# A change to a kernel

A Trainium2 kernel in raw Bass. Each change is traced through the code before it is run; then its result is given, and at the end why.

## The inputs

The reference program's inputs, by name, type and shape:

~~~text
x: float32 [32, 128, 128]
ctx_1024: float32 [32, 128, 128]
g_xattn: float32 [4]
g_ffn: float32 [4]
L0_xattn_Wq: float32 [128, 128]
L0_xattn_bq: float32 [128]
L0_xattn_Wk: float32 [128, 32]
L0_xattn_bk: float32 [32]
L0_xattn_Wv: float32 [128, 32]
L0_xattn_bv: float32 [32]
L0_xattn_Wo: float32 [128, 128]
L0_xattn_bo: float32 [128]
L0_ffn_Wr: float32 [128, 8]
L0_ffn_router_bias: float32 [8]
L0_ffn_Wg: float32 [4, 128, 64]
L0_ffn_Wu: float32 [4, 128, 64]
L0_ffn_Wd: float32 [4, 64, 128]
L0_ffn_conv_w: float32 [4, 1, 128]
L0_ffn_conv_b: float32 [128]
L1_xattn_Wq: float32 [128, 128]
L1_xattn_Wk: float32 [128, 128]
L1_xattn_Wv: float32 [128, 128]
L1_ffn_w1: float32 [512, 128]
L1_ffn_conv_w: float32 [512, 1, 3]
L1_ffn_conv_b: float32 [512]
L1_ffn_w2: float32 [128, 512]
L2_xattn_Wq: float32 [128, 128]
L2_xattn_bq: float32 [128]
L2_xattn_Wk: float32 [128, 128]
L2_xattn_bk: float32 [128]
L2_xattn_Wv: float32 [128, 128]
L2_xattn_bv: float32 [128]
L2_ffn_Wg: float32 [128, 128]
L2_ffn_bg: float32 [128]
L2_ffn_We: float32 [8, 128, 128]
L2_ffn_be: float32 [8, 128]
L3_xattn_ln_gamma: float32 [128]
L3_xattn_ln_beta: float32 [128]
L3_xattn_w_q: float32 [128, 1024]
L3_xattn_w_kv: float32 [128, 2048]
L3_xattn_w_out: float32 [1024, 128]
L3_xattn_b_out: float32 [128]
L3_xattn_gate: float32 [1]
L3_ffn_keys: float32 [16, 128]
L3_ffn_w1: float32 [16, 512, 128]
L3_ffn_b1: float32 [16, 512]
L3_ffn_w2: float32 [16, 128, 512]
L3_ffn_b2: float32 [16, 128]
L3_ffn_rw: float32 [16, 128]
L3_ffn_rb: float32 [16]
~~~

## The kernel

This version passes the check below. Parts that the changes do not touch are left out, as marked.

~~~python
from contextlib import ExitStack
import concourse.bass as bass
from concourse import mybir
F32 = mybir.dt.float32
BF16 = mybir.dt.bfloat16
U32 = mybir.dt.uint32
I32 = mybir.dt.int32
ACT = mybir.ActivationFunctionType
ALU = mybir.AluOpType
AX = mybir.AxisListType.X
P = 128
B = 32
CB = 4
NC = B // CB
W = CB * P
HEADS = 16
# ... lines 17 to 35 left out
E3, H3, TOP3 = 16, 512, 4
K3 = H3 // P
EL3 = 4
TOKENS = B * P
REGION = TOKENS + P
ROW3 = P + 1
UNUSED = E3 * REGION
# ... lines 43 to 45 left out
NT = -(-(TOKENS * TOP3 // P + E3 - 1) // SLOTS3) * SLOTS3
GROUPS3 = NT // SLOTS3
PREFILLED_F0 = 6
SC = CB * TOP3
NOWHERE = float(1 << 22)
EPS = 1e-5
ROUND = 1.5 * 2.0 ** 23
MASKED = -1e30
ARENA = 31000
# ... lines 55 to 60 left out
PAIRS = 2 * CB
class Steps:
    def __init__(self, eng, sem):
        self.eng, self.sem, self.base, self.off, self.k, self.at = eng, sem, 0, 0, 0, None
    def loop(self, per):
        self.base, self.off, self.per = self.base + self.k, 0, per
# ... lines 67 to 72 left out
        self.base, self.off, self.k = self.base + self.per * n, 0, 0
# ... lines 74 to 83 left out
    def held(self, ins, mark):
        self(ins)
        self.eng.sem_inc(mark, 1)
# ... lines 87 to 94 left out
def flamingo(nc, a, out):
    ctx = ExitStack()
    with ctx:
        def sb(name, shape, dt=F32):
            return ctx.enter_context(nc.sbuf_tensor(name, shape, dt))
        sems = {}
        def sem(name):
            if name not in sems:
                sems[name] = ctx.enter_context(nc.semaphore(name))
            return sems[name]
        bank = [ctx.enter_context(nc.psum_tensor(f"bank{i}", [P, W], F32)) for i in range(8)]
# ... lines 106 to 112 left out
        ident = sb("ident", [P, P])
        ident16 = sb("ident16", [P, P], BF16)
        ones = sb("ones", [P, P])
        iota8 = sb("iota8", [P, E3])
        round3 = sb("round_constant", [P, 1])
        earlier = sb("earlier", [P, P])
        gates = sb("gates", [P, 9])
        gate3 = sb("gate3", [P, 1])
        graw = sb("graw", [P, 9])
        stats = sb("stats", [P, CB, 6])
        mv = sb("mv", [P, CB, 2])
        ve = sb("ve", [P, CB])
        mhalf = sb("mhalf", [P, CB])
        rstd = sb("rstd", [P, CB])
# ... lines 127 to 136 left out
        tmp = sb("tmp", [P, CB, P])
        tmp2 = sb("tmp2", [P, CB, P])
        arena = sb("arena", [P, ARENA])
        used = [0]
        def fresh():
            used[0] = 0
        def ar(shape, dt=F32):
            n = 1
            for s in shape[1:]:
                n *= s
            words = n if dt != BF16 else (n + 1) // 2
            v = arena[0:shape[0], used[0]:used[0] + words]
            used[0] += words
            assert used[0] <= ARENA
            v = v if dt == F32 else v.bitcast(dt)
            if len(shape) == 3:
                v = v.rearrange("p (a b) -> p a b", a=shape[1])
            if len(shape) == 4:
                v = v.rearrange("p (a b c) -> p a b c", a=shape[1], b=shape[2])
# ... lines 156 to 161 stand in the diff
        bq0row, bq0 = sb("bq0row", [P, P]), sb("bq0", [P, CB * HEADS, D0])
        bk0g, bv0g, bkv0 = sb("bk0g", [P, 4 * D0]), sb("bv0g", [P, 4 * D0]), sb("bkv0", [P, KV0])
        wr0, rb0 = sb("wr0", [P, R0]), sb("rb0", [P, R0])
# ... lines 165 to 178 left out
        wv3, wo3, bo3 = sb("wv3", [P, HEADS * D3]), sb("wo3", [P, 8, P]), sb("bo3", [P, P])
        wr3, rb3 = sb("wr3", [P, E3]), sb("rb3", [P, E3])
# ... lines 181 to 199 left out
        used[0] = LATE
# ... lines 201 to 258 left out
        rows3 = ar([P, SC, ROW3])
        rowsu3 = arena[:, used[0] - SC * ROW3:used[0]].bitcast(U32).rearrange("p (q d) -> p q d", q=SC)
        lg3 = ar([P, CB, E3])
        x23, es3 = ar([P, CB]), ar([P, CB])
        top3, idx3, idf3 = ar([P, CB, 8]), ar([P, CB, 8], U32), ar([P, CB, TOP3])
        ex3 = ar([P, CB, TOP3])
        wt3 = ar([P, B * TOP3])
        oh3, dst3 = ar([P, SC, E3]), ar([P, CB, E3])
        ohs3 = ar([P, CB, E3])
        to3, goes3 = ar([P, SC]), ar([P, SC])
        di3 = ar([P, SC], U32)
        run3, first3 = ar([P, E3]), ar([P, E3])
        xr3 = tmp2
# ... lines 272 to 293 stand in the diff
            return (flat_wv3 if q < SC // 2 else flat_wo3)[:, q % (SC // 2), :]
        sent = nc.dram_tensor("dispatched_rows", (UNUSED + P, ROW3), F32, kind="Internal").ap()
        sent_out = nc.dram_tensor("expert_outputs", (TOP3 * TOKENS, P), F32, kind="Internal").ap()
# ... lines 297 to 337 left out
        s_xdone = sem("x_done")
# ... lines 339 to 343 left out
        def stage_start(eng, s):
            eng.wait_ge(s_xdone, NC * s + 1)
# ... lines 346 to 353 left out
        STAGE = {n: i for i, n in enumerate(("A0", "F0", "A1", "F1", "A2", "F2", "A3", "F3"))}
        n_loads, n_first = len(SETUP_LOADS), len(FIRST_LOADS)
        @block.sync
        def _(sp):
# ... lines 358 to 382 left out
            for st, before in (("A1", 0), ("A2", NC)):
                for p in range(2):
                    if st == "A1":
                        sp.wait_ge(sem("A0_slice"), (NC - 2 + p) * kA0 + 2)
                    else:
                        sp.wait_ge(sem("A12_v"), before - 1 + p)
                    load_context(p, p)
                if st == "A1":
                    sp.dma_start(sent[UNUSED:UNUSED + P, :], padf3[:, :]).then_inc(sem("F3_prefilled"), 16)
# ... lines 392 to 394 left out
                with sp.Fori(0, NC // 2 - 1) as i:
                    for p in range(2):
                        sp.wait_ge(sem("A12_v"), i * 2 + (p + 1 + before))
                        load_context(i * 2 + (p + 2), p)
            for p in range(2):
                sp.wait_ge(sem("A12_v"), 2 * NC - 1 + p)
                load_context(p, p)
            with sp.Fori(0, NC // 2 - 1) as i:
# ... lines 403 to 413 stand in the diff
            def load_tile(i, s):
                at = sp.value_load(tab3[0:1, 1, bass.ds(i, 1)], min_val=0, max_val=UNUSED)
                sp.dma_start(xt3[:, s, :], sent[bass.ds(at, P), :]).then_inc(sem(f"F3_tiles_loaded{s // GROUP3}"), 16)
            for s in range(SLOTS3):
                load_tile(s, s)
            with sp.Fori(1, GROUPS3) as g:
                for s in range(SLOTS3):
                    if s % GROUP3 == 0:
                        sp.wait_ge(sem(f"F3_scattered{s // GROUP3}"), g * (16 * GROUP3))
                    load_tile(g * SLOTS3 + s, s)
            for half in range(SLOTS3 // GROUP3):
                sp.wait_ge(sem(f"F3_scattered{half}"), GROUPS3 * GROUP3 * 16)
            s_out = sem("out_stored")
            for c in range(NC):
                sp.dma_start(combined[:, c, :, :, :].rearrange("t j k d -> t j (k d)"),
                             sent_out[c * W * TOP3:(c + 1) * W * TOP3, :].rearrange("(j t k) d -> t j (k d)", t=P, k=TOP3))\
                    .then_inc(sem(f"F3_outputs_loaded{c}"), 16)
            with sp.Fori(0, NC) as c:
                sp.wait_ge(s_xdone, c + (NC * STAGE["F3"] + 2))
                sp.dma_start(out.rearrange("b t d -> t b d")[:, bass.ds(c * CB, CB), :], x[:, bass.ds(c * CB, CB), :]).then_inc(s_out, 16)
            sp.wait_ge(s_out, 16 * NC)
        @block.gpsimd
        def _(pl):
# ... lines 437 to 442 stand in the diff
                                  pattern=[[-1, P]], channel_multiplier=1))
            pl.tensor_copy(ident16[:, :], ident[:, :])
            pl.memset(ones[:, :], 1.0)
# ... lines 446 to 450 left out
            step(pl.affine_select(out=causal[:, :], in_=causal[:, :], compare_op=ALU.is_ge, fill=MASKED, base=0,
                                  pattern=[[1, P]], channel_multiplier=-1))
            step(pl.memset(earlier[:, :], 1.0))
            step(pl.affine_select(out=earlier[:, :], in_=earlier[:, :], compare_op=ALU.is_gt, fill=0.0, base=0,
                                  pattern=[[1, P]], channel_multiplier=-1))
            pl.iota(iota8[:, :], pattern=[[1, E3]], base=0, channel_multiplier=0, allow_small_or_imprecise_dtypes=True).then_inc(s_const, 1)
            def power(st, n):
                pl.wait_ge(s_var, n + (1 + VAR0[st]))
                pl.tensor_tensor(rstd[:, :], ve[:, :], mhalf[:, :], ALU.pow).then_inc(s_rstd, 1)
# ... lines 460 to 466 left out
            def split(c, p, more):
# ... lines 468 to 471 left out
                of = lambda t, like: t.unsqueeze(2).to_broadcast(list(like.shape))
# ... lines 473 to 556 left out
            step(pl.affine_select(out=bemask2[:, :], in_=bemask2[:, :], compare_op=ALU.is_ge, fill=0.0, base=0,
                                  pattern=[[-E2, 3]], channel_multiplier=1))
            step(pl.affine_select(out=bemask2[:, :], in_=bemask2[:, :], compare_op=ALU.is_ge, fill=0.0, base=E2 - 1,
                                  pattern=[[E2, 3]], channel_multiplier=-1))
# ... lines 561 to 564 left out
            pl.tensor_copy(select2[:, :, :], ident16[0:E2, 0:E2].unsqueeze(2).to_broadcast([E2, E2, P])).then_inc(sem("F2_constants"), 1)
# ... lines 566 to 568 left out
            pl.iota(goes3[:, :].rearrange("p (j k) -> p j k", j=CB), pattern=[[P * TOP3, CB], [1, TOP3]], base=0, channel_multiplier=TOP3,
                    allow_small_or_imprecise_dtypes=True)
            pl.iota(first3[:, :], pattern=[[REGION, E3]], base=0, channel_multiplier=0, allow_small_or_imprecise_dtypes=True)\
                .then_inc(sem("F3_constants"), 1)
            pl.sem_inc(sem("F3_rows_free"), 1)
            def inverse_deviation(c):
                pl.wait_ge(sem("F3_variance"), c + 1)
                pl.tensor_tensor(rstd[:, :], ve[:, :], mhalf[:, :], ALU.pow).then_inc(sem("F3_inverse_deviation"), 1)
            def rows_complete(c):
# ... lines 578 to 594 stand in the diff
                for w in range(3):
                    pl.wait_ge(sem("A3_scores"), c * (2 * PAIRS) + (4 * PAIRS + 2 * w + 1))
                    pl.sem_inc(s_held, 1)
                    send(range((w + 1) * SENT3, (w + 2) * SENT3))
                inverse_deviation(c + 1)
                send(range(4 * SENT3, SC))
                if ahead:
                    power("A3", c * 2 + 8)
# ... lines 603 to 605 left out
            for n in range(6):
                power("A3", n)
            pl.wait_ge(sem("F3_prefilled"), 16 * (E3 + 1))
            inverse_deviation(0)
            power("A3", 6)
            power("A3", 7)
            with pl.Fori(0, NC - 4) as c:
# ... lines 613 to 624 stand in the diff
                    pl.sem_inc(s_held, 1)
                    pl.indirect_dma_start(sent_out, bass.IndirectOffsetOnAxis(xtu3[:, s, P:P + 1], 0), yt3[:, s, :], None,
                                          bounds_check=TOP3 * TOKENS - 1, oob_is_err=False).then_inc(sem(f"F3_scattered{s // GROUP3}"), 16)
        @block.tensor
        def _(pe):
            pe.wait_ge(s_const, 1)
            pe.wait_ge(s_first, 16 * n_first)
            def setup():
# ... lines 633 to 635 left out
                nc.tensor.matmul(bank[6][:, 0:2], ones[:, :], part[:, :], start=True, stop=True)
                nc.tensor.matmul(bank[6][:, 2:2 + E3], ones[:, :], keysq[:, :], start=True, stop=True).then_inc(s_setup, 1)
                pe.wait_ge(s_setup, SUMS_READ)
            def transpose_x(st, c):
                pe.wait_ge(s_xn, c + (1 + XN0[st]))
# ... lines 641 to 662 stand in the diff
                def piece(c, p, s, first=False):
                    A = slice_bank(s, first)
# ... lines 665 to 758 left out
            def heads3():
                def piece(c, p, s, first=False):
# ... lines 761 to 776 left out
                    else:
                        j, half = divmod(s - 1 - HEADS, 2)
# ... lines 779 to 781 left out
                def scores(c, p, w):
                    j, half = divmod(w, 2)
# ... lines 784 to 792 left out
                                last.then_inc(sem("A3_scores"), 1)
                def probs_T(c, w):
                    for side in range(2):
                        pe.wait_ge(sem("A3_normal"), c * (2 * PAIRS) + (2 * w + side + 1))
# ... lines 797 to 799 left out
                        last.then_inc(sem("A3_pT_full"), 1)
                def values(c, p, w):
                    j, half = divmod(w % PAIRS, 2)
                    pe.wait_ge(sem("A3_pT"), c * (2 * PAIRS) + (2 * w + 2))
                    reach(pe, "A3_oT", c, PAIRS, w)
                    for i in range(HQ):
                        for side in range(2):
                            last = nc.tensor.matmul(bank[4][D3 * side:D3 * side + D3, i * P:i * P + P], v3[p][:, j, 2 * HQ * half + 2 * i + side, :],
                                                    pT3(w, side)[:, i, :], start=True, stop=True)
                    last.then_inc(sem("A3_pv"), 1)
                def project(c, j):
                    if j == 0:
                        pe.wait_ge(s_xdone, c + (NC * STAGE["A3"] + 1))
# ... lines 813 to 818 stand in the diff
                    last.then_inc(sem("A3_y"), 1)
                def body(c, p, more, first=False, live=True):
                    for w in range(PAIRS if live else DRAIN3):
# ... lines 822 to 826 left out
                        if w % 2 == 0 and (not first and w < 4):
                            project(c - 1, (w - 4) % PAIRS // 2)
# ... lines 829 to 831 left out
                            probs_T(c, w - 1)
                        if (live and w >= 2) or (not first and w < 2):
# ... lines 834 to 841 stand in the diff
                with pe.Fori(0, NC // 2 - 2) as i:
                    for p in range(2):
# ... lines 844 to 894 left out
            def single(st):
# ... lines 896 to 907 left out
                def projected(c, p, first=False):
                    if not first:
                        pe.wait_ge(sem("A12_v_sb"), c + before - 1)
                    at = bank[1 + 3 * p]
# ... lines 912 to 922 left out
                def scores(c, first=False):
# ... lines 924 to 930 left out
                    for j in range(CB):
                        js = slice(j * P, j * P + P)
# ... lines 933 to 941 left out
                def pv(c, p):
# ... lines 943 to 946 left out
                    src = pr[:, p] if st == "A1" else pT[:, 0]
# ... lines 948 to 1040 left out
            def chosen(c):
# ... lines 1042 to 1086 left out
            f2(NC - 1, 1, False)
            back(NC - 1)
            stage_start(pe, STAGE["A3"])
# ... lines 1090 to 1096 stand in the diff
            def up(n, s):
                pe.wait_ge(sem("F3_tile_xT"), n + 1)
                pe.wait_ge(sem("F3_tile_weights"), n + 1)
# ... lines 1100 to 1125 left out
            for i, c in enumerate(MIXED3):
                pe.wait_ge(sem(f"F3_outputs_loaded{c}"), 16)
                pe.wait_ge(sem("F3_diagonals"), i + 1)
                if i >= 2:
                    pe.wait_ge(s_xdone, NC * STAGE["F3"] + 2 + MIXED3[i - 2])
# ... lines 1131 to 1136 left out
        def _(act):
            copy = lambda o, i: nc.scalar.activation(o, i, ACT.Copy)
            aff = lambda o, i, s, b: nc.scalar.activation(o, i, ACT.Identity, bias=b, scale=s)
            exp = lambda o, i: nc.scalar.activation(o, i, ACT.Exp)
            s_held = sem("held")
# ... lines 1142 to 1158 stand in the diff
                    A = slice_bank(s, first)
                    A16 = A[:, :].bitcast(BF16)
                    act.wait_ge(sem("A0_slice"), c * kA + (s + 1))
                    gone = sem("A0_slice_gone")
                    if s == 0:
                        copy(xnT[:, :], A[:, :]).then_inc(sem("A0_xnT"), 1)
# ... lines 1165 to 1167 left out
                    if s < 3:
                        if s == 1:
                            copy(kvraw0[:, :, :], A[:, 0:CB * KV0].rearrange("p (j d) -> p j d", j=CB)).then_inc(sem("A0_raw"), 1)
# ... lines 1171 to 1176 left out
                    if s == 3:
                        for q in range(2):
                            half = slice(q * (P // 2), (q + 1) * (P // 2))
# ... lines 1180 to 1225 left out
            def heads3():
                def piece(c, p, s, first=False):
# ... lines 1228 to 1237 left out
                    else:
                        j, half = divmod(s - 1 - HEADS, 2)
# ... lines 1240 to 1253 left out
                def probs_T(c, w, side):
                    act.wait_ge(sem("A3_pT_full"), c * (2 * PAIRS) + (2 * w + side + 1))
                    reach(act, "A3_pv", c, PAIRS, w - 1)
                    copy(pT3(w, side), b4(2 + side)).then_inc(sem("A3_pT"), 1)
                def body(c, p, more, first=False, live=True):
                    for w in range(PAIRS if live else DRAIN3):
# ... lines 1260 to 1264 left out
                                piece(c + 1, 1 - p, s)
                        for side in range(2):
                            if (live and w >= 1) or (not first and w < 1):
# ... lines 1268 to 1275 stand in the diff
                    piece(0, 0, s, first=True)
                body(0, 0, True, True)
                with act.Fori(0, NC // 2 - 2) as i:
# ... lines 1279 to 1288 left out
            def f0(c):
                act.wait_ge(sem("F0_xT"), c + 1)
                copy(xnT[:, :], bank[0][:, :]).then_inc(sem("F0_xnT"), 1)
                copy(cin0[:, :, TAPS0 - 1:TAPS0 - 1 + P], b4(0)).then_inc(sem("F0_conv_in"), 1)
# ... lines 1293 to 1449 left out
                    f2(i * 2 + (p + 1), 1 - p, True)
            f2(NC - 1, 1, False)
            stage_start(act, STAGE["A3"])
# ... lines 1453 to 1459 stand in the diff
                for q in range(SC):
                    at = MIXED3[i] * SC + q
                    last = nc.scalar.activation(diagonal(i, q), ident[:, :], ACT.Copy, scale=wt3[:, at:at + 1])
# ... lines 1463 to 1465 left out
            def tile_T(n, s):
                act.wait_ge(sem("F3_tile_T"), n + 1)
                copy(xnT[:, (s % 4) * P:(s % 4) * P + P], bank[6 + s % 2][:, 0:P]).then_inc(sem("F3_tile_xT"), 1)
# ... lines 1469 to 1488 left out
        def _(dve):
            v = nc.vector
            step = Steps(dve, sem("vector_steps"))
            s_held = sem("held")
# ... lines 1493 to 1500 left out
            def setup():
# ... lines 1502 to 1512 left out
                step(v.tensor_tensor(rb3[:, :], rb3[:, :], bank[6][:, 2:2 + E3], ALU.subtract))
                dve.sem_inc(s_setup, 1)
                for t, (src, wsc, wq) in enumerate(((w1n[:, :], wsc1, w1q[:, :]),
                                                    (w2n[:, :, :].rearrange("p k d -> p (k d)"), wsc2, w2q[:, :, :].rearrange("p k d -> p (k d)")))):
                    step(v.reciprocal(rs[:, t:t + 1], wsc[:, :]))
                    step(v.tensor_scalar(wabs[:, t, :], src, rs[:, t:t + 1], ROUND, ALU.mult, ALU.add))
                    step(v.tensor_scalar(wabs[:, t, :], wabs[:, t, :], ROUND, 1.0, ALU.subtract, ALU.min))
# ... lines 1520 to 1530 stand in the diff
                v.tensor_scalar(ve[:, :].unsqueeze(2), mv[:, :, 1:2], EPS, None, ALU.add).then_inc(s_var, 1)
            def norm_apply(st, c, src, n=None, ready=True, free=None):
                dve.wait_ge(s_rstd, (c if n is None else n) + (1 + VAR0[st]))
                if free is not None:
                    dve.wait_ge(*free)
                for j in range(CB):
                    last = v.tensor_scalar(xn[:, j, :], src[:, j, :], mv[:, j, 0:1], rstd[:, j:j + 1], ALU.subtract, ALU.mult)
# ... lines 1538 to 1541 left out
            def xc(c):
                return x[:, bass.ds(c * CB, CB), :]
            def less_max(src, dst, slot, st):
# ... lines 1545 to 1605 stand in the diff
                    dve.wait_ge(sem("A0_scores"), n0 + (u + 1))
                    if not (first and u < 4):
                        dve.wait_ge(sem("A0_pT_full"), n0 + (u - 3))
                    less_max(b4(u % 2), ex[:, u % 4, :, :], u % 2, "A0")
                def normal(c, u):
# ... lines 1611 to 1617 left out
                    v.tensor_tensor(on0[:, j % 2, :].rearrange("p (q i d) -> p q i d", q=QUARTERS, d=D0), o[:, :, :, 0:D0],
                                    sums0.to_broadcast([P, QUARTERS, HQ, D0]), ALU.mult).then_inc(sem("A0_normal"), 1)
# ... lines 1620 to 1669 left out
            def heads3():
                def maxima(c, w):
                    for side in range(2):
                        dve.wait_ge(sem("A3_scores"), c * (2 * PAIRS) + (2 * w + side + 1))
# ... lines 1674 to 1678 left out
                def values(c, w):
                    j, half = divmod(w % PAIRS, 2)
                    dve.wait_ge(sem("A3_pv"), c * PAIRS + (w + 1))
                    if half == 0:
                        reach(dve, "A3_y", c, CB, w // 2 - 1)
                    v.tensor_copy(oT3[:, j % 2, HQ * half:HQ * half + HQ, :], b4(4)).then_inc(sem("A3_oT"), 1)
                def front(c, k):
# ... lines 1686 to 1688 left out
                    if k == 1:
                        norm_apply("A3", c, xc(c), n=c * 2, ready=False, free=(sem("A3_xnT"), c) if not isinstance(c, int) or c else None)
                    if k == 2:
                        norm_stats(xn)
                        norm_var("A3")
                    if k == 3:
                        norm_apply("A3", c, xn, n=c * 2 + 1)
                def residual(c):
# ... lines 1697 to 1710 stand in the diff
                            front(c + 2, w - 3)
                        if (live and w >= 2) or (not first and w < 2):
                            values(c, w - 2)
                        if live:
                            normal(c, w, 1)
                dve.wait_ge(sem("F3_constants"), 1)
                step(v.tensor_copy(run3[:, :], first3[:, :]))
# ... lines 1718 to 2014 left out
            f2(NC - 1, 1, False, False)
            residual2(NC - 1, 1)
# ... lines 2017 to 2043 stand in the diff
            dve.wait_ge(sem("F3_weights_loaded"), 16 * 2 * (E3 // EL3))
            dve.wait_ge(sem("F3_b2_loaded"), 16)
            dve.sem_inc(sem("F3_down"), 3)
            dve.sem_inc(sem("F3_output"), 2)
            def weights(n, s):
                e = dve.value_load(tab3[0:1, 0, bass.ds(n, 1)], min_val=0, max_val=E3 - 1)
                if not isinstance(n, int) or n >= 4:
# ... lines 2051 to 2116 left out
~~~

## The check

Each version is built for the chip and then run in the instruction-level simulator with its race detector on. The run must end, and the outputs must be finite and agree with the reference within bounds. A version can fail by a data race, a semaphore race, a deadlock, NaN or inf, wrong values, a read of memory that it has not written, or a refusal by the build. The simulator fills memory that was never written with NaN and refuses most reads of bytes that still belong to an earlier tile. The race detector takes semaphore waits and drains, with what follows from them, as order. Queue order serves between TensorE's matmuls and transposes, except in the row-tile case below; on another engine it does not order a compute instruction's write after an earlier compute instruction's read, whatever the distance. It also counts as data races, when nothing orders them, two engines on one PSUM bank and 32-partition quadrant, reads included; two matmuls from different row tiles of one tiling mode into one bank and quadrant; and two Pool instructions in which different Q7 cores both read or both write the same 16 partitions, the cores being counted from each operand's start partition. A wait on an engine's compute instruction covers its earlier compute instructions. Most reads of SBUF or PSUM bytes last written under another tensor's name are refused, padding included.

## Change 1, to the kernel above

~~~diff
--- before.py
+++ after.py
@@ -156,6 +156,8 @@
             return v
         padf3 = sb("padf3", [P, ROW3])
         padu3 = padf3[:, :].bitcast(U32)
+        iota3 = sb("iota3", [E3, NT])
+        lastdi3 = sb("last_places", [P, SC], U32)
         wq0, wkv0 = sb("wq0", [P, P]), sb("wkv0", [P, 2, 4 * D0])
         wkvs0 = sb("wkvs0", [P, KV0])
         wo0, bo0 = sb("wo0", [P, P]), sb("bo0", [P, P])
@@ -272,22 +274,33 @@
         xrT3 = we2[:, 0:W]
         fresh()
         w1T3, w2T3 = ar([P, E3, H3]), ar([P, E3, H3])
+        last3 = ar([P, SC, ROW3])
+        lastu3 = arena[:, used[0] - SC * ROW3:used[0]].bitcast(U32).rearrange("p (q d) -> p q d", q=SC)
         combined = arena[:, 0:NC * TOP3 * W].rearrange("p (c j k d) -> p c j k d", c=NC, k=TOP3, j=CB)
         w1c3, w2c3, b1c3 = ar([P, 4, H3]), ar([P, 4, H3]), ar([P, 4, K3])
-        cum3 = ar([P, 2, E3])
-        cnt3, tl3 = ar([P, E3], I32), ar([P, E3])
+        cnt3, tl3, tlf3 = ar([E3, E3], I32), ar([E3, E3]), ar([E3, E3])
+        tiles3, before3, step3 = ar([E3, 1]), ar([E3, 1]), ar([E3, P])
+        rank3, until3 = ar([E3, NT]), ar([E3, NT])
         tabf3, tab3 = ar([1, 2, NT]), ar([1, 2, NT], I32)
-        iota3 = ar([1, NT])
         at = used[0]
         xt3 = ar([P, SLOTS3, ROW3])
         xtu3 = arena[:, at:used[0]].bitcast(U32).rearrange("p (s d) -> p s d", s=SLOTS3)
         yt3 = ar([P, SLOTS3, P])
-        until3 = arena[0:1, at:at + NT * E3].rearrange("p (i e) -> p i e", i=NT)
         b2c3 = tmp
         b2b3 = att[:, 0:2].rearrange("p a s j t -> p (a s j t)")
         h3 = att[:, 2].rearrange("p s k t -> p s (k t)")
         flat_wqk3 = wqk3[:, :, :].rearrange("p a (q t) -> p (a q) t", t=P)
         flat_wv3, flat_wo3 = wv3[:, :].rearrange("p (q t) -> p q t", t=P), wo3[:, :, :]
+        ALL = tuple(range(CB))
+        HALVES = ((0, 1), (2, 3))
+        def route_bank(c, half):
+            if half is not None:
+                return bank[6 - half]
+            return bank[5 if isinstance(c, int) and c == NC - 2 else 7]
+        def rows_of(half):
+            return (rows3, rowsu3, di3) if half is None else (last3, lastu3, lastdi3)
+        def qs_of(js):
+            return slice(js[0] * TOP3, (js[-1] + 1) * TOP3)
         def diagonal(i, q):
             if i % 2 == 0:
                 return flat_wqk3[:, q, :]
@@ -403,11 +416,14 @@
                 for p in range(2):
                     sp.wait_ge(sem("A3_slice"), i * (2 * SLICES3) + (p + 1) * SLICES3)
                     load_context(i * 2 + (p + 2), p)
-            stage_start(sp, STAGE["F3"])
             s_w = sem("F3_weights_loaded")
+            sp.wait_ge(sem("A3_scores"), (NC - 1) * (2 * PAIRS))
             for e in range(0, E3, EL3):
                 sp.dma_start(w1T3[:, e:e + EL3, :], a["L3_ffn_w1"][:, e:e + EL3, :]).then_inc(s_w, 16)
+            sp.wait_ge(sem("A3_scores"), NC * (2 * PAIRS))
+            for e in range(0, E3, EL3):
                 sp.dma_start(w2T3[:, e:e + EL3, :], a["L3_ffn_w2"][:, e:e + EL3, :]).then_inc(s_w, 16)
+            sp.wait_ge(sem("A3_pT_full"), NC * (2 * PAIRS))
             sp.dma_start(b2b3[:, :], rows(a["L3_ffn_b2"].rearrange("e d -> (e d)"))).then_inc(sem("F3_b2_loaded"), 16)
             sp.wait_ge(sem("F3_table"), 1)
             sp.wait_ge(sem("F3_dispatched"), 16 * SC * NC)
@@ -437,6 +453,7 @@
             step = Steps(pl, sem("pool_steps"))
             s_held = sem("held")
             step(pl.memset(wd0[:, :, :], 0.0))
+            pl.iota(iota3[:, :], pattern=[[1, NT]], base=0, channel_multiplier=0, allow_small_or_imprecise_dtypes=True)
             pl.memset(rstd[:, :], 0.0).then_inc(s_zero, 1)
             step(pl.memset(ident[:, :], 0.0))
             step(pl.affine_select(out=ident[:, :], in_=ident[:, :], compare_op=ALU.not_equal, fill=1.0, base=0,
@@ -578,17 +595,14 @@
                 pl.wait_ge(sem("F3_rows_copied"), c + 2)
                 pl.wait_ge(sem("F3_rows_ready"), c + 1)
                 pl.sem_inc(s_held, 1)
-            def send(qs):
+            def send(qs, half=None):
+                held, _, places = rows_of(half)
                 for q in qs:
-                    pl.indirect_dma_start(sent, bass.IndirectOffsetOnAxis(di3[:, q:q + 1], 0), rows3[:, q, :], None)\
+                    pl.indirect_dma_start(sent, bass.IndirectOffsetOnAxis(places[:, q:q + 1], 0), held[:, q, :], None)\
                         .then_inc(sem("F3_dispatched"), 16)
             def rows_sent(c):
                 pl.wait_ge(sem("F3_dispatched"), c * (16 * SC) + 16 * SC)
                 pl.sem_inc(sem("F3_rows_free"), 1)
-            def dispatch(c):
-                rows_complete(c)
-                send(range(SC))
-                rows_sent(c)
             def dispatch_beside(c, ahead):
                 rows_complete(c)
                 send(range(SENT3))
@@ -613,12 +627,14 @@
                 dispatch_beside(c, True)
             for c in (NC - 4, NC - 3):
                 dispatch_beside(c, False)
-            dispatch(NC - 2)
-            stage_start(pl, STAGE["F3"])
-            pl.iota(iota3[:, :], pattern=[[1, NT]], base=0, channel_multiplier=0, allow_small_or_imprecise_dtypes=True)\
-                .then_inc(sem("F3_constants"), 1)
+            rows_complete(NC - 2)
+            send(range(SC // 4))
             inverse_deviation(NC - 1)
-            dispatch(NC - 1)
+            send(range(SC // 4, SC))
+            inverse_deviation(NC)
+            for half in range(2):
+                rows_complete(NC - 1 + half)
+                send(range(half * SC // 2, (half + 1) * SC // 2), half)
             with pl.Fori(0, GROUPS3) as g:
                 for s in range(SLOTS3):
                     pl.wait_ge(sem("F3_output"), g * SLOTS3 + (s + 3))
@@ -641,22 +657,24 @@
                 for j in range(CB):
                     last = nc.tensor.transpose(bank[0][:, j * P:j * P + P], xn[:, j, :], ident[:, :])
                 return last
-            def routing(c, u):
+            def routing(c, u, half=None):
+                js, at = ALL if half is None else HALVES[half], route_bank(c, half)
+                n = len(js) * E3
                 if u == 8:
                     pe.wait_ge(sem("F3_normalised"), c + 1)
-                    for j in range(CB):
-                        last = nc.tensor.transpose(bank[7][:, j * P:j * P + P], xr3[:, j, :], ident[:, :])
+                    for j in js:
+                        last = nc.tensor.transpose(at[:, j * P:j * P + P], xr3[:, j, :], ident[:, :])
                     last.then_inc(sem("F3_routing"), 1)
                 if u == 9:
                     pe.wait_ge(sem("F3_xnT"), c + 1)
-                    for j in range(CB):
-                        last = nc.tensor.matmul(bank[7][:, 2 * P + j * E3:2 * P + j * E3 + E3], xrT3[:, j * P:j * P + P], wr3[:, :], start=True, stop=True)
+                    for i, j in enumerate(js):
+                        last = nc.tensor.matmul(at[:, 2 * P + i * E3:2 * P + i * E3 + E3], xrT3[:, j * P:j * P + P], wr3[:, :], start=True, stop=True)
                     last.then_inc(sem("F3_routing"), 1)
                 if u == 12:
                     pe.wait_ge(sem("F3_chosen"), c + 1)
-                    chosen = ohs3[:, :, :].rearrange("p j e -> p (j e)")
-                    nc.tensor.matmul(bank[7][:, 2 * P:2 * P + CB * E3], earlier[:, :], chosen, start=True, stop=True)
-                    nc.tensor.matmul(bank[7][:, 2 * P + CB * E3:2 * P + 2 * CB * E3], ones[:, :], chosen, start=True, stop=True)\
+                    chosen = ohs3[:, js[0]:js[-1] + 1, :].rearrange("p j e -> p (j e)")
+                    nc.tensor.matmul(at[:, 2 * P:2 * P + n], earlier[:, :], chosen, start=True, stop=True)
+                    nc.tensor.matmul(at[:, 2 * P + n:2 * P + 2 * n], ones[:, :], chosen, start=True, stop=True)\
                         .then_inc(sem("F3_routing"), 1)
             def heads0():
                 kA = len(SLICES0)
@@ -813,6 +831,8 @@
                         reach(pe, "F3_xnT", c, 1, 0)
                     if j == 2:
                         reach(pe, "F3_rows_ready", c, 1, 0)
+                        if isinstance(c, int) and c == NC - 1:
+                            pe.wait_ge(sem("A3_half_read"), 1)
                     pe.wait_ge(sem("A3_oT"), c * PAIRS + (2 * j + 2))
                     for k in range(8):
                         last = nc.tensor.matmul(bank[7][:, j * P:j * P + P], oT3[:, j % 2, k, :], wo3[:, k, :], start=(k == 0), stop=(k == 7))
@@ -834,8 +854,12 @@
                             values(c, p if w >= 2 else 1 - p, w - 2)
                         for s in mine[1:]:
                             piece(c + 1, 1 - p, s)
-                        if live and not first and w in (3, 4, 6):
+                        if live and not first and more and w in (3, 4, 6):
                             routing(c - 1, {3: 8, 4: 9, 6: 12}[w])
+                        if live and not more and w in (3, 4, 5):
+                            routing(c - 1, {3: 8, 4: 9, 5: 12}[w])
+                        if not live:
+                            routing(c - 1, {0: 8, 1: 9, 2: 12}[w], 0)
                 for s in range(SLICES3):
                     piece(0, 0, s, first=True)
                 body(0, 0, True, True)
@@ -1090,7 +1114,12 @@
             heads3()
             stage_start(pe, STAGE["F3"])
             for u in (8, 9, 12):
-                routing(NC - 1, u)
+                routing(NC, u, 1)
+            pe.wait_ge(sem("F3_tiles_counted"), 1)
+            nc.tensor.matmul(bank[5][:, 0:1], earlier[0:E3, :], tiles3[:, :], start=True, stop=True).then_inc(sem("F3_tiles_before"), 1)
+            pe.wait_ge(sem("F3_tiles_reached"), 1)
+            nc.tensor.matmul(bank[4][:, 0:NT], ones[0:E3, :], until3[:, :], start=True, stop=True)
+            nc.tensor.matmul(bank[4][:, NT:2 * NT], step3[:, :], until3[:, :], start=True, stop=True).then_inc(sem("F3_tile_sums"), 1)
             def tile_T(turn, s):
                 pe.wait_ge(sem(f"F3_tiles_loaded{s % SLOTS3 // GROUP3}"), turn * (16 * GROUP3) + 16 * GROUP3)
                 nc.tensor.transpose(bank[6 + s % 2][:, 0:P], xt3[:, s % SLOTS3, 0:P], ident[:, :]).then_inc(sem("F3_tile_T"), 1)
@@ -1142,17 +1171,24 @@
             def setup():
                 act.wait_ge(s_load, 16 * n_loads)
                 nc.scalar.activation(gates[:, :], graw[:, :], ACT.Tanh).then_inc(s_setup, 1)
-            def routing(c, u):
+            def routing(c, u, half=None):
+                js = ALL if half is None else HALVES[half]
+                n, of = len(js), slice(js[0], js[-1] + 1)
                 if u == 8:
                     act.wait_ge(sem("F3_routing"), c * 3 + 1)
-                    copy(xrT3, bank[7][:, :]).then_inc(sem("F3_xnT"), 1)
+                    at = slice(js[0] * P, (js[-1] + 1) * P)
+                    copy(xrT3[:, at], route_bank(c, half)[:, at]).then_inc(sem("F3_xnT"), 1)
                 if u == 9:
-                    act.wait_ge(sem("F3_rows_free"), c + 1)
-                    copy(rows3[:, :, 0:P].rearrange("p (j k) d -> p j k d", j=CB), xr3[:, :, :].unsqueeze(2).to_broadcast([P, CB, TOP3, P]))\
-                        .then_inc(sem("F3_rows_copied"), 1)
+                    if half is None:
+                        act.wait_ge(sem("F3_rows_free"), c + 1)
+                    else:
+                        act.wait_ge(sem("F3_normalised"), c + 1)
+                        act.wait_ge(sem("A3_pv"), (NC - 1) * PAIRS)
+                    copy(rows_of(half)[0][:, qs_of(js), 0:P].rearrange("p (j k) d -> p j k d", j=n),
+                         xr3[:, of, :].unsqueeze(2).to_broadcast([P, n, TOP3, P])).then_inc(sem("F3_rows_copied"), 1)
                 if u == 10:
                     act.wait_ge(sem("F3_less_max"), c + 1)
-                    exp(ex3[:, :, :], top3[:, :, 0:TOP3]).then_inc(sem("F3_exp"), 1)
+                    exp(ex3[:, of, :], top3[:, of, 0:TOP3]).then_inc(sem("F3_exp"), 1)
             def heads0():
                 kA = len(SLICES0)
                 def piece(c, p, s, first=False):
@@ -1268,8 +1304,14 @@
                                 probs_T(c, w - 1, side)
                             for s in mine[2 + side:3 + side]:
                                 piece(c + 1, 1 - p, s)
-                        if live and not first and w in (3, 5, 6):
+                        if live and not first and more and w in (3, 5, 6):
                             routing(c - 1, {3: 8, 5: 9, 6: 10}[w])
+                        if live and not more:
+                            for u in {3: (8,), 5: (9, 10)}.get(w, ()):
+                                routing(c - 1, u)
+                        if not live:
+                            for u in {0: (8,), 1: (9,), 2: (10,)}[w]:
+                                routing(c - 1, u, 0)
                 act.sem_inc(sem("A3_slice_gone"), 1)
                 act.sem_inc(sem("F3_rows_copied"), 1)
                 for s in range(SLICES3):
@@ -1453,7 +1495,7 @@
             heads3()
             stage_start(act, STAGE["F3"])
             for u in (8, 9, 10):
-                routing(NC - 1, u)
+                routing(NC, u, 1)
             def diagonals(i):
                 if i >= 2:
                     act.wait_ge(sem("F3_mixed"), i - 1)
@@ -1520,11 +1562,11 @@
                     step(v.tensor_scalar(wq, wabs[:, t, :], -1.0, None, ALU.max))
                     step(v.tensor_scalar(wsc[:, :], wsc[:, :], 1.0 / 127, None, ALU.mult))
                 dve.sem_inc(s_setup, 1)
-            def norm_stats(src):
-                for j in range(CB):
+            def norm_stats(src, js=range(CB)):
+                for j in js:
                     last = v.bn_stats(stats[:, j, :], src[:, j, :])
                 step.held(last, s_held)
-                for j in range(CB):
+                for j in js:
                     last = v.bn_aggr(mv[:, j, :], stats[:, j, :])
                 step(last)
             def norm_var(st):
@@ -1545,61 +1587,71 @@
                 step(v.tensor_reduce(nm[:, slot, :], src, AX, ALU.max))
                 v.tensor_tensor(dst, src, nm[:, slot, :].unsqueeze(2).to_broadcast([P, CB, P]), ALU.subtract)\
                     .then_inc(sem(st + "_less_max"), 1)
-            def routing(c, u):
+            def routing(c, u, half=None):
+                js = ALL if half is None else HALVES[half]
+                n, of, qs = len(js), slice(js[0], js[-1] + 1), qs_of(js)
+                at, (_, tags, places) = route_bank(c, half), rows_of(half)
+                chunk = c if half is None else NC - 1
                 if u == 6:
-                    dve.wait_ge(s_xdone, c + (NC * STAGE["A3"] + 2))
-                    dve.sem_inc(s_held, 1)
-                    norm_stats(xc(c))
-                    v.tensor_scalar(ve[:, :].unsqueeze(2), mv[:, :, 1:2], EPS, None, ALU.add).then_inc(sem("F3_variance"), 1)
+                    if half != 0:
+                        dve.wait_ge(s_xdone, chunk + (NC * STAGE["A3"] + 2))
+                        dve.sem_inc(s_held, 1)
+                    norm_stats(xc(chunk), js)
+                    v.tensor_scalar(ve[:, of].unsqueeze(2), mv[:, of, 1:2], EPS, None, ALU.add).then_inc(sem("F3_variance"), 1)
                 if u == 7:
                     dve.wait_ge(sem("F3_inverse_deviation"), c + 1)
                     dve.wait_ge(sem("F3_rows_copied"), c + 1)
-                    for j in range(CB):
-                        last = v.tensor_scalar(xr3[:, j, :], xc(c)[:, j, :], mv[:, j, 0:1], rstd[:, j:j + 1], ALU.subtract, ALU.mult)
+                    for j in js:
+                        last = v.tensor_scalar(xr3[:, j, :], xc(chunk)[:, j, :], mv[:, j, 0:1], rstd[:, j:j + 1], ALU.subtract, ALU.mult)
                     last.then_inc(sem("F3_normalised"), 1)
                 if u == 8:
                     dve.wait_ge(sem("F3_normalised"), c + 1)
                     dve.sem_inc(s_held, 1)
-                    step(v.tensor_tensor(tmp[:, :, :], xr3[:, :, :], xr3[:, :, :], ALU.mult))
-                    step(v.tensor_reduce(x23[:, :], tmp[:, :, :], AX, ALU.add))
+                    step(v.tensor_tensor(tmp[:, of, :], xr3[:, of, :], xr3[:, of, :], ALU.mult))
+                    step(v.tensor_reduce(x23[:, of], tmp[:, of, :], AX, ALU.add))
                 if u == 9:
                     dve.wait_ge(sem("F3_routing"), c * 3 + 2)
-                    lgp = bank[7][:, 2 * P:2 * P + CB * E3].rearrange("p (j e) -> p j e", j=CB)
-                    step(v.tensor_tensor(lg3[:, :, :], lgp, rb3[:, :].unsqueeze(1).to_broadcast([P, CB, E3]), ALU.add))
-                    step.held(v.tensor_tensor(lg3[:, :, :], lg3[:, :, :], x23[:, :].unsqueeze(2).to_broadcast([P, CB, E3]), ALU.subtract), s_held)
-                    for j in range(CB):
+                    lgp = at[:, 2 * P:2 * P + n * E3].rearrange("p (j e) -> p j e", j=n)
+                    step(v.tensor_tensor(lg3[:, of, :], lgp, rb3[:, :].unsqueeze(1).to_broadcast([P, n, E3]), ALU.add))
+                    step.held(v.tensor_tensor(lg3[:, of, :], lg3[:, of, :], x23[:, of].unsqueeze(2).to_broadcast([P, n, E3]), ALU.subtract), s_held)
+                    for j in js:
                         last = v.max(top3[:, j, :], lg3[:, j, :])
                     step.held(last, s_held)
-                    for j in range(CB):
+                    for j in js:
                         last = v.max_index(idx3[:, j, :], top3[:, j, :], lg3[:, j, :])
                     step(last)
                 if u == 10:
-                    dve.wait_ge(sem("F3_rows_free"), c + 1)
-                    step(v.tensor_copy(rowsu3[:, :, P:P + 1], goes3[:, :].unsqueeze(2)))
-                    v.tensor_scalar(goes3[:, :], goes3[:, :], float(W * TOP3), None, ALU.add)
-                    v.tensor_copy(idf3[:, :, :], idx3[:, :, 0:TOP3])
-                    step(v.tensor_copy(es3[:, :].unsqueeze(2), top3[:, :, 0:1]))
-                    v.tensor_tensor(top3[:, :, 0:TOP3], top3[:, :, 0:TOP3], es3[:, :].unsqueeze(2).to_broadcast([P, CB, TOP3]), ALU.subtract)\
+                    if half is None:
+                        dve.wait_ge(sem("F3_rows_free"), c + 1)
+                    else:
+                        dve.wait_ge(sem("A3_pv"), (NC - 1) * PAIRS)
+                    step(v.tensor_copy(tags[:, qs, P:P + 1], goes3[:, qs].unsqueeze(2)))
+                    if half is None:
+                        v.tensor_scalar(goes3[:, :], goes3[:, :], float(W * TOP3), None, ALU.add)
+                    v.tensor_copy(idf3[:, of, :], idx3[:, of, 0:TOP3])
+                    step(v.tensor_copy(es3[:, of].unsqueeze(2), top3[:, of, 0:1]))
+                    v.tensor_tensor(top3[:, of, 0:TOP3], top3[:, of, 0:TOP3], es3[:, of].unsqueeze(2).to_broadcast([P, n, TOP3]), ALU.subtract)\
                         .then_inc(sem("F3_less_max"), 1)
-                    step(v.tensor_tensor(oh3[:, :, :], iota8[:, :].unsqueeze(1).to_broadcast([P, SC, E3]),
-                                         idf3[:, :, :].rearrange("p j k -> p (j k)").unsqueeze(2).to_broadcast([P, SC, E3]), ALU.is_equal))
-                    v.tensor_reduce(ohs3[:, :, :], oh3[:, :, :].rearrange("p (j k) e -> p j e k", j=CB), AX, ALU.add).then_inc(sem("F3_chosen"), 1)
+                    step(v.tensor_tensor(oh3[:, qs, :], iota8[:, :].unsqueeze(1).to_broadcast([P, n * TOP3, E3]),
+                                         idf3[:, of, :].rearrange("p j k -> p (j k)").unsqueeze(2).to_broadcast([P, n * TOP3, E3]), ALU.is_equal))
+                    v.tensor_reduce(ohs3[:, of, :], oh3[:, qs, :].rearrange("p (j k) e -> p j e k", j=n), AX, ALU.add).then_inc(sem("F3_chosen"), 1)
                 if u == 12:
+                    dve.wait_ge(sem("F3_routing"), c * 3 + 3)
+                    for i, j in enumerate(js):
+                        rank = 2 * P + i * E3
+                        step(v.tensor_tensor(dst3[:, j, :], at[:, rank:rank + E3], run3[:, :], ALU.add))
+                        step(v.tensor_tensor(run3[:, :], at[:, rank + n * E3:rank + n * E3 + E3], run3[:, :], ALU.add))
+                    o4 = oh3[:, qs, :].rearrange("p (j k) e -> p j k e", j=n)
+                    step(v.tensor_tensor(o4, o4, dst3[:, of, :].unsqueeze(2).to_broadcast([P, n, TOP3, E3]), ALU.mult))
+                    step(v.tensor_reduce(to3[:, qs], oh3[:, qs, :], AX, ALU.add))
+                    v.tensor_copy(places[:, qs], to3[:, qs]).then_inc(sem("F3_rows_ready"), 1)
                     dve.wait_ge(sem("F3_exp"), c + 1)
-                    step(v.tensor_reduce(es3[:, :], ex3[:, :, :], AX, ALU.add))
-                    step(v.reciprocal(es3[:, :], es3[:, :]))
-                    step(v.tensor_scalar(es3[:, :], es3[:, :], gates[:, 7:8], None, ALU.mult))
-                    step(v.tensor_tensor(wt3[:, bass.ds(c * SC, SC)].rearrange("p (j k) -> p j k", j=CB), ex3[:, :, :],
-                                         es3[:, :].unsqueeze(2).to_broadcast([P, CB, TOP3]), ALU.mult))
-                    dve.wait_ge(sem("F3_routing"), c * 3 + 3)
-                    for j in range(CB):
-                        at = 2 * P + j * E3
-                        step(v.tensor_tensor(dst3[:, j, :], bank[7][:, at:at + E3], run3[:, :], ALU.add))
-                        step(v.tensor_tensor(run3[:, :], bank[7][:, at + CB * E3:at + CB * E3 + E3], run3[:, :], ALU.add))
-                    o4 = oh3[:, :, :].rearrange("p (j k) e -> p j k e", j=CB)
-                    step(v.tensor_tensor(o4, o4, dst3[:, :, :].unsqueeze(2).to_broadcast([P, CB, TOP3, E3]), ALU.mult))
-                    step(v.tensor_reduce(to3[:, :], oh3[:, :, :], AX, ALU.add))
-                    v.tensor_copy(di3[:, :], to3[:, :]).then_inc(sem("F3_rows_ready"), 1)
+                    step(v.tensor_reduce(es3[:, of], ex3[:, of, :], AX, ALU.add))
+                    step(v.reciprocal(es3[:, of], es3[:, of]))
+                    step(v.tensor_scalar(es3[:, of], es3[:, of], gates[:, 7:8], None, ALU.mult))
+                    kept = wt3[:, bass.ds(c * SC, SC)] if half is None else wt3[:, chunk * SC + qs.start:chunk * SC + qs.stop]
+                    step(v.tensor_tensor(kept.rearrange("p (j k) -> p j k", j=n), ex3[:, of, :],
+                                         es3[:, of].unsqueeze(2).to_broadcast([P, n, TOP3]), ALU.mult))
             def heads0():
                 parts = (3, 5, 8, 12, 14)
                 def softmax(n0, u, first):
@@ -1697,14 +1749,42 @@
                     dve.wait_ge(sem("A3_y"), c * CB + CB)
                     step(v.tensor_tensor(tmp[:, :, :], b4(7), bo3[:, :].unsqueeze(1).to_broadcast([P, CB, P]), ALU.add))
                     v.scalar_tensor_tensor(xc(c), tmp[:, :, :], gate3[:, 0:1], xc(c), ALU.mult, ALU.add).then_inc(s_xdone, 1)
+                def residual_half(c, half):
+                    js = HALVES[half]
+                    at, of = slice(js[0] * P, (js[-1] + 1) * P), slice(js[0], js[-1] + 1)
+                    dve.wait_ge(sem("A3_y"), c * CB + js[-1] + 1)
+                    step(v.tensor_tensor(tmp[:, of, :], bank[7][:, at].rearrange("p (j d) -> p j d", j=len(js)),
+                                         bo3[:, :].unsqueeze(1).to_broadcast([P, len(js), P]), ALU.add))
+                    dve.sem_inc(sem("A3_half_read"), 1)
+                    last = v.scalar_tensor_tensor(xc(c)[:, of, :], tmp[:, of, :], gate3[:, 0:1], xc(c)[:, of, :], ALU.mult, ALU.add)
+                    if half:
+                        last.then_inc(s_xdone, 1)
+                    else:
+                        step(last)
                 def body(c, p, more, first=False, live=True, ahead=True):
                     for w in range(PAIRS if live else DRAIN3):
                         if live:
                             maxima(c, w)
                             normal(c, w, 0)
-                        if w == 2 and not first:
+                        if w == 2 and not first and live:
                             residual(c - 1)
-                        if live and not first:
+                        if live and not more:
+                            for u in {2: (6,), 3: (7, 8), 5: (9, 10), 6: (12,)}.get(w, ()):
+                                routing(c - 1, u)
+                            if w == 7:
+                                residual_half(c, 0)
+                                routing(c, 6, 0)
+                        if not live:
+                            if w < 2:
+                                values(c, w - 2)
+                            for u in {0: (7, 8), 1: (9, 10)}.get(w, ()):
+                                routing(c - 1, u, 0)
+                            if w == 2:
+                                residual_half(c - 1, 1)
+                                routing(c, 6, 1)
+                                routing(c - 1, 12, 0)
+                            continue
+                        if live and not first and more:
                             for u in {2: (6,), 3: (7,), 4: (8,), 5: (9,), 6: (10,), 7: (12,)}.get(w, ()):
                                 routing(c - 1, u)
                         if more and ahead and 3 <= w < 7:
@@ -2017,27 +2097,25 @@
             stage_start(dve, STAGE["A3"])
             heads3()
             stage_start(dve, STAGE["F3"])
-            for u in (6, 7, 8, 9, 10, 12):
-                routing(NC - 1, u)
-            dve.wait_ge(sem("F3_constants"), 2)
-            step(v.tensor_tensor(cum3[:, 0, :], run3[:, :], first3[:, :], ALU.subtract))
-            step(v.tensor_scalar(cnt3[:, :], cum3[:, 0, :], float(P - 1), None, ALU.add))
+            for u in (7, 8, 9, 10, 12):
+                routing(NC, u, 1)
+            step(v.tensor_tensor(tl3[:, :], run3[0:E3, :], first3[0:E3, :], ALU.subtract))
+            step(v.tensor_scalar(cnt3[:, :], tl3[:, :], float(P - 1), None, ALU.add))
             step(v.tensor_single_scalar(cnt3[:, :], cnt3[:, :], P.bit_length() - 1, ALU.arith_shift_right))
-            step(v.tensor_copy(tl3[:, :], cnt3[:, :]))
-            step(v.tensor_copy(cum3[:, 0, :], tl3[:, :]))
-            n, lag = 0, 1
-            while lag < E3:
-                v.tensor_copy(cum3[:, 1 - n, 0:lag], cum3[:, n, 0:lag])
-                step(v.tensor_tensor(cum3[:, 1 - n, lag:E3], cum3[:, n, lag:E3], cum3[:, n, 0:E3 - lag], ALU.add))
-                n, lag = 1 - n, 2 * lag
-            step(v.tensor_tensor(until3[:, :, :], cum3[0:1, n, :].unsqueeze(1).to_broadcast([1, NT, E3]),
-                                 iota3[:, :].unsqueeze(2).to_broadcast([1, NT, E3]), ALU.is_le))
-            step(v.tensor_reduce(tabf3[:, 0, :], until3[:, :, :], AX, ALU.add))
-            step(v.tensor_scalar(tabf3[:, 0, :], tabf3[:, 0, :], float(E3 - 1), None, ALU.min))
-            step(v.tensor_scalar(tl3[:, :], tl3[:, :], -float(P), float(REGION), ALU.mult, ALU.add))
-            step(v.tensor_tensor(until3[:, :, :], until3[:, :, :], tl3[0:1, :].unsqueeze(1).to_broadcast([1, NT, E3]), ALU.mult))
-            step(v.tensor_reduce(tabf3[:, 1, :], until3[:, :, :], AX, ALU.add))
-            step(v.scalar_tensor_tensor(tabf3[:, 1, :], iota3[:, :], float(P), tabf3[:, 1, :], ALU.mult, ALU.add))
+            step(v.tensor_copy(tlf3[:, :], cnt3[:, :]))
+            step(v.tensor_tensor(tl3[:, :], tlf3[:, :], ident[0:E3, 0:E3], ALU.mult))
+            v.tensor_reduce(tiles3[:, :], tl3[:, :], AX, ALU.add).then_inc(sem("F3_tiles_counted"), 1)
+            dve.wait_ge(sem("F3_tiles_counted"), 1)
+            step(v.tensor_scalar(rank3[:, :], iota3[:, :], tiles3[:, 0:1], None, ALU.subtract))
+            step(v.tensor_scalar(step3[:, :], ones[0:E3, :], tiles3[:, 0:1], -float(P), ALU.mult, ALU.mult))
+            step(v.tensor_scalar(step3[:, :], step3[:, :], float(REGION), None, ALU.add))
+            dve.wait_ge(sem("F3_tiles_before"), 1)
+            step(v.tensor_copy(before3[:, :], bank[5][0:E3, 0:1]))
+            v.tensor_scalar(until3[:, :], rank3[:, :], before3[:, 0:1], None, ALU.is_ge).then_inc(sem("F3_tiles_reached"), 1)
+            dve.wait_ge(sem("F3_tile_sums"), 1)
+            dve.sem_inc(s_held, 1)
+            step(v.tensor_scalar(tabf3[:, 0, :], bank[4][0:1, 0:NT], float(E3 - 1), None, ALU.min))
+            step(v.scalar_tensor_tensor(tabf3[:, 1, :], iota3[0:1, :], float(P), bank[4][0:1, NT:2 * NT], ALU.mult, ALU.add))
             step(v.tensor_scalar(tabf3[:, 1, :], tabf3[:, 1, :], float(UNUSED), None, ALU.min))
             v.tensor_copy(tab3[:, :, :], tabf3[:, :, :]).then_inc(sem("F3_table"), 1)
             dve.wait_ge(sem("F3_table"), 1)
~~~

### Trace

1. Hunks in order.
 - `iota3` [16, NT] and `lastdi3` become named tensors.
 - Arena: `last3`/`lastu3` follow `w2T3`. Table scratch becomes `tlf3, tiles3, before3, step3, rank3, until3`. Adds `route_bank`, `rows_of`, `qs_of`.
 - SP: the F3 start wait becomes `A3_scores` and `A3_pT_full` waits before w1, w2 and b2.
 - Pool: early iota, halved final sends, `dispatch` removed.
 - PE: routing by halves (banks 5 and 6), `A3_half_read`, new routing slots, table matmuls in banks 5 and 4.
 - ACT: halves, `A3_pv` wait.
 - DVE: halves, weights computed after `F3_rows_ready`, `residual_half`, a new table computation.

2. Names. `iota3` is written by Pool before `F3_constants`, and DVE waits on that at the A3 start; a wait on a later Pool instruction covers it. The removed second `F3_constants` increment goes with the removed `wait_ge(..., 2)`. The two named tensors add about 640 bytes per partition.

3. Arena. `w1T3` is 0:8192, `w2T3` 8192:16384, and `last3` 16384:18448. `combined` is 8*4*512 = 16384 words, so it does not reach `last3`. Scratch follows at 22560. Do the early DMAs hit live A3 tensors? w1 waits for `(NC-1)*16` = 112 scores, the end of chunk 6. w2 waits for 128, the end of chunk 7. `last3` waits for `A3_pv` 56, the end of the values of chunk 6. The A3 layout is left out; these three thresholds fit query/key tiles of parity 0, of parity 1, then `v3[0]`. No printed line shows a conflict.

4. Indices. Chunks 0..6 use c, half 0 uses 7, and half 1 uses 8. `F3_rows_copied` starts at 1 and ends at 1+7+2 = 10. `rows_complete(8)` asks for 10 copied and 9 ready, which are reached. SP asks for 16*16*8 dispatched; 7*16 + 8 + 8 = 128 sends of 16 give exactly that. `F3_rows_free` for chunk 6 needs 7: the initial 1 plus chunks 0..5. Halves use `last3`, so no later free is needed.

5. Body 7 (`more` false). DVE w=2 gives variance 7. Pool reaches `inverse_deviation(6)` inside `dispatch_beside(5)` after score 7*16+5, which PE issues at w=2. DVE w=3 normalises, PE w=3 transposes into bank 5, and ACT w=3 copies. PE w=4 makes the logits. DVE w=5 does 9 and 10, and `F3_chosen` does not wait for the exp. PE w=5 runs `earlier`/`ones` after it, and DVE w=6 reads. Could PE at the end of w=5 block what DVE needs at w=5? The scores of w=5 are earlier in PE's body, so there is no cycle.

6. Is bank 5 free at w=3? No pieces run in body 7. PE waits on `F3_normalised`, which follows the DVE maxima and normal of w=3. That normal follows ACT's w=3 exponentials of side 0, which follow ACT's evacuations of the last slices. Readers are covered transitively.

7. Bank 7 under the half residual. At w=7 DVE waits `A3_y` 7*4+2, from projections 0 and 1 at PE w=4 and 6. Projection 1 needs `A3_oT` 60, given by DVE at w=5. `A3_half_read` is incremented after `step`, and PE waits for it before projection 2, so the DVE read and PE write do not meet in bank 7. The second increment of `A3_half_read` needs projection 3, after PE's wait, so it cannot satisfy that wait instead.

8. Drain. Pool: rows of chunk 6, four sends, `inverse_deviation(7)`, which needs variance 8 from DVE w=7. DVE w=0: `values(8,-2)`, then 7 with `F3_inverse_deviation` 8. PE w=0: projection 2, transposes of tile 7, values, then u=8 in bank 6. DVE w=1 takes `values(8,-1)` before u=9, giving PE its `A3_oT` 64 for projection 3 at w=2. PE then runs u=12 after `F3_chosen` 8. DVE w=2 adds half 1, gives variance 9, then reads u=12. Every wait has an earlier producer. The dictionaries indexed by w need DRAIN3 of 3; its definition is left out, though projections at w=0 and 2 and the w=2 residual agree with 3.

9. Statistics overlap. The second `pow` overwrites all of `rstd`, columns 0:2 included. It waits on variance 9, from a DVE instruction after the half-0 reads, which covers them. DVE rewrites `ve[:, 2:4]` only after `F3_inverse_deviation` 8, when the first `pow` has ended.

10. Half 1 geometry. Transposes go to columns 256:512 of bank 5 and logits to 256:288. The logits wait for `F3_xnT`, after the ACT copy. `i` indexes the bank and `j` the tensors in matmul and reader alike. u=12 writes 256:320, with totals at `rank + n*E3`, matching `2*P+n`. `goes3` advances only in full chunks, so after chunk 6 it holds chunk 7's values, and each half takes its own slice.

11. Moved weights. `F3_rows_ready` now precedes the write of `wt3`. Is that signal used for `wt3`? Its printed waiters are Pool sends, which use rows and places, and `project`, which needs bank 7 read; the places and the bank read precede the signal, and for the copied rows `rows_complete` waits for `F3_rows_copied` as well. `ex3` and `es3` are protected by the `F3_exp` wait and by steps. `top3` is rewritten only after that same wait. ACT's `diagonals` reads `wt3` with no wait of its own for `i` below 2; its calls are left out.

12. Table. `run3` is equal on all partitions. tlf3*ident then reduce puts expert e's tile count on partition e. `earlier[p,m]` is 1 for m>p, so bank 5 row m holds the exclusive sum. `iota - tiles >= before` equals inclusive sum <= i, the old `is_le`. The `ones` sum is the expert index. `step3` is REGION - P*tiles, constant over columns, so row 0 of the second product is the old offset. Both outputs take 2*NT columns; NT is near 144, and 288 fits in 512. Matmul operands sit on partitions 0:16, and each DVE instruction has one PSUM tensor input.

13. Bank order in the table. PE writes bank 5 after `F3_tiles_counted`, later than DVE's half-1 reads. Bank 4 follows the F3 stage start, after the last `values`. SP loads the tiles only after `F3_table`, and tile work waits for them, so DVE's bank-4 reads end first. `step3` is stepped before `F3_tiles_reached`.

14. b2 goes into `att[:, 0:2]` after all `A3_pT_full`, when the transposes have read the probabilities. The placement of pT3 is left out, and no printed line contradicts it.

15. Weighing: counts, banks, values and waits agree in every traced place. The riskiest new access is the early DMA and `last3` writes into the arena, closed as far as printed by `A3_scores` 112/128 and `A3_pv` 56. The forecast is a pass, with doubt on the left-out layout.

Verdict before the run: it passes the check (chance of passing: 75 in 100).

### Result

The version passed the check. It also gave the right result on a Trainium2 chip.

## Why change 1 passed

A near version failed with a data race:

~~~text
RaceCondition: Single-core race (core 0)
WRITE(arena) without proper synchronization with prior op READ(arena) that updates F3_dispatched to 1552, but this WRITE only waited on F3_dispatched >= 1536.
Prior Instruction I-1382 :  PL DMACopy out=[dt.float32@dispatched_rows_set:[[129, 67712], [1, 129]]] in=[dt.float32@arena_set+27696:[[31000, 128], [1, 129]], dt.uint32@arena_set+30472:[[31000, 128], [1, 1]], R[Pool_last_index_1380]] queue=qPoolDynamic mode=Copy oob_is_err=True cce_op=AluOpType.bypass single_packet=False ant_dge_precooked=False  update:S[F3_dispatched]+=16
[cut]
~~~

From that version to this one:

~~~diff
--- before.py
+++ after.py
@@ -158,4 +158,5 @@
         padu3 = padf3[:, :].bitcast(U32)
         iota3 = sb("iota3", [E3, NT])
+        lastdi3 = sb("last_places", [P, SC], U32)
         wq0, wkv0 = sb("wq0", [P, P]), sb("wkv0", [P, 2, 4 * D0])
         wkvs0 = sb("wkvs0", [P, KV0])
@@ -298,5 +299,5 @@
             return bank[5 if isinstance(c, int) and c == NC - 2 else 7]
         def rows_of(half):
-            return (rows3, rowsu3) if half is None else (last3, lastu3)
+            return (rows3, rowsu3, di3) if half is None else (last3, lastu3, lastdi3)
         def qs_of(js):
             return slice(js[0] * TOP3, (js[-1] + 1) * TOP3)
@@ -595,7 +596,8 @@
                 pl.wait_ge(sem("F3_rows_ready"), c + 1)
                 pl.sem_inc(s_held, 1)
-            def send(qs, of=rows3):
+            def send(qs, half=None):
+                held, _, places = rows_of(half)
                 for q in qs:
-                    pl.indirect_dma_start(sent, bass.IndirectOffsetOnAxis(di3[:, q:q + 1], 0), of[:, q, :], None)\
+                    pl.indirect_dma_start(sent, bass.IndirectOffsetOnAxis(places[:, q:q + 1], 0), held[:, q, :], None)\
                         .then_inc(sem("F3_dispatched"), 16)
             def rows_sent(c):
@@ -633,5 +635,5 @@
             for half in range(2):
                 rows_complete(NC - 1 + half)
-                send(range(half * SC // 2, (half + 1) * SC // 2), last3)
+                send(range(half * SC // 2, (half + 1) * SC // 2), half)
             with pl.Fori(0, GROUPS3) as g:
                 for s in range(SLOTS3):
@@ -1589,5 +1591,5 @@
                 js = ALL if half is None else HALVES[half]
                 n, of, qs = len(js), slice(js[0], js[-1] + 1), qs_of(js)
-                at, tags = route_bank(c, half), rows_of(half)[1]
+                at, (_, tags, places) = route_bank(c, half), rows_of(half)
                 chunk = c if half is None else NC - 1
                 if u == 6:
@@ -1643,5 +1645,5 @@
                     step(v.tensor_tensor(o4, o4, dst3[:, of, :].unsqueeze(2).to_broadcast([P, n, TOP3, E3]), ALU.mult))
                     step(v.tensor_reduce(to3[:, qs], oh3[:, qs, :], AX, ALU.add))
-                    v.tensor_copy(di3[:, qs], to3[:, qs]).then_inc(sem("F3_rows_ready"), 1)
+                    v.tensor_copy(places[:, qs], to3[:, qs]).then_inc(sem("F3_rows_ready"), 1)
                     dve.wait_ge(sem("F3_exp"), c + 1)
                     step(v.tensor_reduce(es3[:, of], ex3[:, of, :], AX, ALU.add))
~~~

The easiest break is the index list. Pool's sends of chunk `NC - 2` read `di3` as offsets, and nothing waits for those sends before half 0 of the last chunk computes its own offsets. For halves the change drops `dve.wait_ge(sem("F3_rows_free"), c + 1)`. The wait on `F3_inverse_deviation` shows at most that four sends were issued, not that they landed.

What keeps it right is `lastdi3`. `rows_of(half)` gives it to both sides: DVE writes `places[:, qs]`, and Pool reads `places[:, q:q + 1]` after `rows_complete`. Half 0 uses columns 0:8 and half 1 uses 8:16, so the halves do not meet either.

The near version gave the halves their own rows but wrote `di3[:, qs]`. Its message fits: 1536 = 16*16*6, chunks 0 to 5 sent. 1552 is the first send of chunk 6, whose offsets are the uint32 operand in the arena. The writer is not named; likely it is `v.tensor_copy(di3[:, qs], to3[:, qs])` of half 0.

The deciding rule is the checker's, shown by the message. The Trainium skill's DMA page agrees that data has moved for certain only at the full completion count.

The trace in hindsight. The forecast was right. The deciding point was passed over: step 4 says "Halves use `last3`, so no later free is needed", which covers the rows but not the offsets in `di3`. Step 11 mentions "rows and places" without asking whether chunk 6's sends still read the old places. Recounted: 128 sends, 16*128 = 2048, 1+7+2 = 10, 16384+2064 = 18448. Steps 3, 6 and 14, DRAIN3 in step 8, the diagonals in step 11 and NT in step 12 rested on left-out lines. The pass settles, for the checker, the doubts on the early arena loads, on bank 5 and on the placement of the b2 load.

To carry over. When a buffer is duplicated so that a wait for an indirect DMA can be dropped, list every operand that the DMA reads, the offset list as well as the data, and check that each has its own copy or a wait for completion.
